# A change to a kernel

A Trainium2 kernel in Tile for eight cores. Each change is traced through the code before it is run; then its result is given, and at the end why.

## The inputs

From the reference program:

~~~python
kernel_name = 'mk_recurrent_d1_jaxref_r8_ce0326'
~~~

The reference program's inputs, by name, type and shape, before any split over the cores:

~~~text
L0_attn_x: bfloat16 [16, 256, 128]
L0_attn_x_r: bfloat16 [1, 1, 128]
L0_attn_x_w: bfloat16 [1, 1, 128]
L0_attn_x_k: bfloat16 [1, 1, 128]
L0_attn_x_v: bfloat16 [1, 1, 128]
L0_attn_x_a: bfloat16 [1, 1, 128]
L0_attn_x_g: bfloat16 [1, 1, 128]
L0_attn_W_r: bfloat16 [128, 128]
L0_attn_W_w: bfloat16 [128, 128]
L0_attn_W_k: bfloat16 [128, 128]
L0_attn_W_v: bfloat16 [128, 128]
L0_attn_W_a: bfloat16 [128, 128]
L0_attn_W_g: bfloat16 [128, 128]
L0_attn_W_out: bfloat16 [128, 128]
L0_attn_b_out: bfloat16 [128]
L0_attn_gn_w: bfloat16 [128]
L0_attn_gn_b: bfloat16 [128]
L0_ffn_Wg: bfloat16 [4, 128, 4]
L0_ffn_bg: bfloat16 [4, 4]
L0_ffn_W1: bfloat16 [4, 128, 512]
L0_ffn_b1: bfloat16 [4, 512]
L0_ffn_W2: bfloat16 [4, 512, 128]
L0_ffn_b2: bfloat16 [4, 128]
~~~

## The kernel

This version passes the check below.

~~~python
import ml_dtypes
import numpy as np
from concourse import mybir
from concourse.libnrt import PhysicalAddress, get_dma_mask_from_physical, logical_to_physical_core_id
A = mybir.AluOpType
F = mybir.ActivationFunctionType
ET = mybir.EngineType
X = mybir.AxisListType.X
bf16 = mybir.dt.bfloat16
f32 = mybir.dt.float32
i32 = mybir.dt.int32
P = 128
T = 4
E = 4
C = 4
R = 4
PRE = "L0_attn_"
FFN = "L0_ffn_"
MIX = ["x_k", "x_w", "x_a", "x_v", "x_r", "x_g"]
WN = ["W_k", "W_w", "W_a", "W_v", "W_r", "W_g", "W_out"]
JK, JW, JA, JV, JR, JG = range(6)
N_WARM = 6
HEAD = [(0, 0, (0, 1)), (0, 0, (2, 3)), (0, 1, (0, 1)), (0, 1, (2, 3))] + [(1, None, (c,)) for c in range(4)]
ITEMS = [
    HEAD
    + [(2, None, (c,)) for c in range(4)]
    + [(3, 0, (0, 1)), (3, 0, (2, 3)), (3, 1, (0, 1)), (3, 1, (2, 3))]
] * 4
ITEMS[3] = ITEMS[3][:14] + [(3, 12, (0, 1, 2, 3)), (3, 13, (0, 1, 2, 3))]
def _tiles(hf):
    return range(T) if hf is None else (hf - 10,) if hf >= 10 else (2 * hf, 2 * hf + 1)
def input_shard_spec():
    return {"L0_attn_x": (("core_a", "core_b", "hbm"), None, None)}
def _bc(ap, dim, n):
    u = ap.unsqueeze(dim)
    shape = list(u.shape)
    shape[dim] = n
    return u.broadcast_to(shape)
def kernel(tc, ins, outs):
    nc = tc.nc
    ident_np = np.eye(P, dtype=np.float32)
    blk = np.kron(np.eye(16, dtype=np.float32), np.full((8, 8), 0.125, np.float32))
    cst_np = np.concatenate([ident_np, ident_np - blk, blk], axis=1).astype(ml_dtypes.bfloat16)
    cst_d = nc.inline_tensor(cst_np, name="cst_tab")
    sel_np = np.zeros((4, 2, 2, 256), np.float32)
    for c in range(C):
        sel_np[c, c // 2, c % 2, :] = 1.0
    sel_d = nc.inline_tensor(sel_np.reshape(4, 1024).astype(ml_dtypes.bfloat16), name="sel_tab")
    sl3_np = np.kron(np.eye(4, dtype=np.float32), np.ones((1, P), np.float32))
    sl3_d = nc.inline_tensor(sl3_np.astype(ml_dtypes.bfloat16), name="sl3_tab")
    exp_np = np.zeros((P, T, P), np.float32)
    for t in range(T):
        for d in range(P):
            exp_np[16 * t + d // 8, t, d] = 1.0
    exp_d = nc.inline_tensor(exp_np.reshape(P, T * P).astype(ml_dtypes.bfloat16), name="exp_tab")
    with (
        tc.sbuf_pool(name="const", bufs=1) as cp,
        tc.sbuf_pool(name="work", bufs=1) as wp,
        tc.sbuf_pool(name="hm", bufs=5) as hp,
        tc.sbuf_pool(name="rt", bufs=2) as rp,
        tc.psum_pool(name="ph", bufs=4) as ph,
        tc.psum_pool(name="py", bufs=2) as py,
        tc.psum_pool(name="pc", bufs=1) as pc,
    ):
        with tc.manual_schedule(engines={ET.PE, ET.Activation, ET.DVE, ET.SP, ET.Pool}):
            res = _body(tc, ins, cst_d, exp_d, sel_d, sl3_d, cp, wp, hp, rp, ph, py, pc)
            _gather(tc, outs[0], res, wp)
def _body(tc, ins, cst_d, exp_d, sel_d, sl3_d, cp, wp, hp, rp, ph, py, pc):
    nc = tc.nc
    v, g, s, pe = nc.vector, nc.gpsimd, nc.scalar, nc.tensor
    x_t = cp.tile([P, T, P], bf16, name="x_t")
    cst = cp.tile([P, 3 * P], bf16, name="cst")
    ident, img, blk8 = cst[:, 0:P], cst[:, P : 2 * P], cst[:, 2 * P : 3 * P]
    w1 = cp.tile([P, E, 512], bf16, name="w1")
    w2 = cp.tile([P, E, C, P], bf16, name="w2")
    vecb = cp.tile([P, P], bf16, name="vecb")
    vecm = cp.tile([P, P], bf16, name="vecm")
    bgp = cp.tile([P, R * E], bf16, name="bgp")
    b2x = cp.tile([P, T, P], bf16, name="b2x")
    b2y = cp.tile([P, T, P], bf16, name="b2y")
    cwa = cp.tile([P, P], bf16, name="cwa")
    ctk = cp.tile([P, T, P], f32, name="ctk")
    bop = cp.tile([P, P], bf16, name="bop")
    wg = cp.tile([P, R, E], bf16, name="wg")
    ones = cp.tile([P, P], bf16, name="ones")
    wz = cp.tile([P, 512], bf16, name="wz")
    sel = cp.tile([P, 2, 512], bf16, name="sel")
    sel3 = cp.tile([P, 512], bf16, name="sel3")
    wt = [cp.tile([P, 1, P], bf16, name=f"wt{j}") for j in range(7)]
    W1, W2 = ins[FFN + "W1"], ins[FFN + "W2"]
    nc.sync.dma_start(out=x_t[:], in_=ins["L0_attn_x"][:, :, :].flatten().rearrange("(p t d) -> p t d", p=P, t=T))
    s.dma_start(out=cst[:], in_=cst_d[:, :])
    v.memset(wz[:], 0.0)
    g.memset(sel3[:], 0.0)
    v.memset(vecb[:], 0.0)
    v.memset(sel[:], 0.0)
    v.memset(b2x[:], 0.0)
    v.memset(bop[:], 0.0)
    v.memset(vecm[:], 0.0)
    s.dma_start(out=vecb[0:16, :], in_=ins[FFN + "b1"][:, :].rearrange("e (c f) -> (e c) f", c=C))
    nc.sync.dma_start(out=sel[0:4, :, :], in_=sel_d[:, :].rearrange("k (j n) -> k j n", j=2))
    nc.sync.dma_start(out=w1[:, 0, :], in_=W1[0, :, :])
    nc.sync.dma_start(out=w2[:, 0, :, :], in_=W2[0, :, :].rearrange("(c f) h -> f c h", c=C))
    nc.sync.dma_start(out=w1[:, 1:4, :], in_=W1[1:4, :, :].rearrange("e h f -> h e f"))
    for e in range(1, E):
        nc.sync.dma_start(out=w2[:, e, :, :], in_=W2[e, :, :].rearrange("(c f) h -> f c h", c=C))
    for j, n in enumerate(MIX[4:] + ["gn_w", "gn_b"]):
        src = ins[PRE + n]
        nc.sync.dma_start(out=vecm[4 + j : 5 + j, :], in_=src[0, :, :] if j < 2 else src[:].unsqueeze(0))
    for j, n in enumerate(WN[0:3]):
        nc.sync.dma_start_transpose(out=wt[j][:], in_=ins[PRE + n][:, :])
    for t in range(T):
        nc.sync.dma_start(out=b2x[4 * t : 4 * t + 4, t, :], in_=ins[FFN + "b2"][:, :])
    for j, n in enumerate(WN[3:]):
        nc.sync.dma_start_transpose(out=wt[3 + j][:], in_=ins[PRE + n][:, :])
    expm = cp.tile([P, T, P], bf16, name="expm")
    nc.sync.dma_start(out=expm[:], in_=exp_d[:, :].rearrange("p (t d) -> p t d", t=T))
    nc.sync.dma_start(out=sel3[12:16, :], in_=sl3_d[:, :])
    nc.sync.dma_start(out=bop[0:1, :], in_=ins[PRE + "b_out"][:].unsqueeze(0))
    g.memset(bgp[:], 0.0)
    g.dma_start(out=wg[:], in_=ins[FFN + "Wg"][:, :, :].rearrange("r h e -> h r e"))
    g.dma_start(out=bgp[0:1, :], in_=ins[FFN + "bg"][:, :].flatten().unsqueeze(0))
    for j, n in enumerate(MIX[:4]):
        g.dma_start(out=vecm[j : j + 1, :], in_=ins[PRE + n][0, :, :])
    eps = cp.tile([P, 1], f32, name="eps")
    v.memset(eps[:], 1e-5)
    v.memset(ones[:], 0.0)
    v.memset(ones[0:1, :], 1.0)
    thr = cp.tile([P, E, E], f32, name="thr")
    v.memset(thr[:], 1e-37)
    for e in range(E):
        if e:
            v.memset(thr[:, e, 0:e], 0.0)
        v.memset(thr[:, e, e : e + 1], 3e38)
    cw_pad = [cp.tile([P, P], bf16, name=f"cwp{i}") for i in range(2)]
    for t_ in cw_pad:
        g.memset(t_[:], 0.0)
    g.memset(cwa[:], 0.0)
    g.memset(b2y[:], 0.0)
    for r in range(R):
        for t in range(T):
            q = 16 * r + 4 * t
            nc.sync.dma_start(out=b2y[q : q + 4, t, :], in_=ins[FFN + "b2"][:, :])
    for i in range(N_WARM):
        hw = ph.tile([P, 512], f32, name="h")
        pe.matmul(hw[:], lhsT=wz[:, 0:P], rhs=wz[:], start=True, stop=True)
    st = wp.tile([P, T, 6], f32, name="st")
    mv = wp.tile([P, T, 2], f32, name="mv")
    sd = wp.tile([P, T], f32, name="sd")
    rs = wp.tile([P, T], f32, name="rs")
    xn = wp.tile([P, T, P], bf16, name="xn")
    curb = pc.tile([P, T, P], f32, name="cur")
    cur = [curb[:, 0:2, :], curb[:, 2:4, :]]
    xseq = wp.tile([P, 2, 257], bf16, name="xseq")
    g.memset(xseq[:, :, 0:1], 0.0)
    def stats(hf):
        for t in (2 * hf, 2 * hf + 1):
            v.bn_stats(out=st[:, t, :], in_=x_t[:, t, :])
        for t in (2 * hf, 2 * hf + 1):
            v.bn_aggr(out=mv[:, t, :], in_=st[:, t, :])
        k = slice(2 * hf, 2 * hf + 2)
        s.activation(out=sd[:, k], in_=mv[:, k, 1], func=F.Sqrt, bias=eps[:])
    def recip(hf):
        k = slice(2 * hf, 2 * hf + 2)
        v.reciprocal(out=rs[:, k], in_=sd[:, k])
    def norm1(t):
        v.tensor_scalar(
            out=xn[:, t, :], in0=x_t[:, t, :], scalar1=mv[:, t, 0:1], scalar2=rs[:, t : t + 1],
            op0=A.subtract, op1=A.mult,
        )
    def normT(t):
        pe.matmul(curb[:, t, :], lhsT=xn[:, t, :], rhs=ident, start=(t == 0), stop=False, skip_group_check=True)
    curTs = {}
    def cast(r, hf):
        if hf == 0:
            curTs[r] = hp.tile([P, T, P], bf16, name="curT", bufs=2)
        v.tensor_copy(curTs[r][:, 2 * hf : 2 * hf + 2, :], cur[hf])
    b1t = cp.tile([P, 16], f32, name="b1t")
    hts, hms, ys = {}, {}, {}
    biased = set()
    def ht():
        return ph.tile([P, 512], f32, name="h")
    def bias1(r, k):
        h = hts[r, k] = ht()
        biased.add((r, k))
        pe.matmul(h[:], lhsT=vecb[:], rhs=sel[:, k % 2, :] if k < 8 else sel3[:], start=True, stop=False, skip_group_check=True)
    def seed(r, k):
        e, hf, cs = ITEMS[r][k]
        h = hts[r, k] = ht()
        biased.add((r, k))
        b = e * C + cs[0]
        n = len(cs)
        v.tensor_copy(h[:].rearrange("f (c n) -> f c n", c=n), _bc(b1t[:, b : b + n], 2, 512 // n))
    def mm1(r, k):
        e, hf, cs = ITEMS[r][k]
        pre_b = (r, k) in biased
        apart = k == 0 and not pre_b
        if not pre_b:
            hts[r, k] = [ht(), ht()] if apart else ht()
        curT = curTs[r]
        for i, c in enumerate(cs):
            h = hts[r, k][i] if apart else hts[r, k]
            if hf is None:
                o, rhs = h[:], curT[:].rearrange("h t p -> h (t p)")
            else:
                tl = _tiles(hf)
                w = P * len(tl)
                o = h[:, 0:w] if apart else h[:, w * i : w * i + w]
                rhs = curT[:, tl[0] : tl[-1] + 1, :].rearrange("h t p -> h (t p)")
            pe.matmul(
                o, lhsT=w1[:, e, c * P : (c + 1) * P], rhs=rhs, start=not pre_b, stop=True, skip_group_check=pre_b
            )
    def act(r, k):
        e, hf, cs = ITEMS[r][k]
        h = hts.pop((r, k))
        hm = hms[r, k] = hp.tile([P, 512], bf16, name="hm")
        if (r, k) in biased:
            s.activation(out=hm[:], in_=h[:], func=F.Gelu_apprx_tanh)
            return
        w = 512 // len(cs)
        for i, c in enumerate(cs):
            s.activation(
                out=hm[:, w * i : w * i + w], in_=h[i][:, 0:w] if isinstance(h, list) else h[:, w * i : w * i + w], func=F.Gelu_apprx_tanh,
                bias=b1t[:, e * C + c : e * C + c + 1],
            )
    def mm2(r, k):
        e, hf, cs = ITEMS[r][k]
        hm = hms.pop((r, k))
        key = (r, e, hf if e == 3 else None)
        fresh = key not in ys
        if fresh:
            ys[key] = pc.tile([P, T, P], f32, name="yt", tag="cur") if hf == 13 else py.tile([P, T, P], f32, name="y")
        y = ys[key]
        tiles = _tiles(hf)
        for i, c in enumerate(cs):
            for j, t in enumerate(tiles):
                col = (len(tiles) * P * i if hf is not None else 0) + j * P
                pe.matmul(
                    y[:, t, :], lhsT=hm[:, col : col + P], rhs=w2[:, e, c, :],
                    start=fresh, stop=(c == C - 1), skip_group_check=True,
                )
                fresh = False
    lgs = {}
    def logits(r, hf):
        if hf == 0:
            lgs[r] = pc.tile([P, T, E], f32, name="lg", tag="m")
            pe.matmul(
                lgs[r][:], lhsT=ones[:], rhs=_bc(bgp[:, r * E : (r + 1) * E], 1, T),
                start=True, stop=False, skip_group_check=True,
            )
        for t in (2 * hf, 2 * hf + 1):
            pe.matmul(
                lgs[r][:, t, :], lhsT=curTs[r][:, t, :], rhs=wg[:, r, :], start=False, stop=(t == T - 1),
                skip_group_check=True,
            )
    rt = {}
    def router1(r):
        l = rp.tile([P, T, E], f32, name="l")
        v.tensor_copy(l[:], lgs.pop(r)[:])
        d = rp.tile([P, T, E, E], f32, name="d")
        v.tensor_tensor(out=d[:], in0=_bc(l[:], 2, E), in1=_bc(l[:], 3, E), op=A.subtract)
        gt = rp.tile([P, T, E * E], f32, name="gt")
        v.tensor_tensor(
            out=gt[:], in0=d[:].rearrange("p t e f -> p t (e f)"),
            in1=_bc(thr[:].rearrange("p e f -> p (e f)"), 1, T), op=A.is_ge,
        )
        rk = rp.tile([P, T, E], f32, name="rk")
        v.tensor_reduce(out=rk[:], in_=gt[:].rearrange("p t (e f) -> p t e f", e=E), axis=X, op=A.add)
        m2 = rp.tile([P, T, E], f32, name="m2")
        v.tensor_scalar(out=m2[:], in0=rk[:], scalar1=1.5, scalar2=0.5, op0=A.is_lt, op1=A.mult)
        ml = rp.tile([P, T, E], f32, name="ml")
        v.tensor_tensor(out=ml[:], in0=m2[:], in1=l[:], op=A.mult)
        sm = rp.tile([P, T], f32, name="sm")
        v.tensor_reduce(out=sm[:], in_=ml[:], axis=X, op=A.add)
        df = rp.tile([P, T, E], f32, name="df")
        v.tensor_tensor(out=df[:], in0=l[:], in1=_bc(sm[:], 2, E), op=A.subtract)
        rt[r] = (df, m2)
    cws = {}
    def router2(r):
        df, m2 = rt.pop(r)
        th = rp.tile([P, T, E], f32, name="th")
        s.activation(out=th[:], in_=df[:], func=F.Tanh)
        cw = cws[r] = rp.tile([P, T, E], f32, name="cw")
        v.scalar_tensor_tensor(out=cw[:], in0=th[:], scalar=1.0, in1=m2[:], op0=A.add, op1=A.mult)
        c16 = cw[:].rearrange("p t e -> p (t e)")
        if r < R - 1:
            v.tensor_copy(cw_pad[r % 2][:, 0 : T * E], c16)
            g.tensor_copy(cwa[:, 16 * r : 16 * r + 16], c16)
        else:
            v.tensor_copy(cwa[:, 16 * r : 16 * r + 16], c16)
    def zmul(r, e, hf=None):
        y = ys.pop((r, e, hf))
        k = slice(0, T) if hf is None else slice(2 * hf, 2 * hf + 2)
        z = rp.tile([P, T, P], bf16, name="z", bufs=4)
        v.tensor_tensor(out=z[:, k, :], in0=y[:, k, :], in1=_bc(cws[r][:, k, e], 2, P), op=A.mult)
        return z
    def add(a, b):
        o = rp.tile([P, T, P], bf16, name="a2", bufs=3)
        v.tensor_tensor(out=o[:], in0=a[:], in1=b[:], op=A.add)
        return o
    def tr_acc(hf, z):
        for t in (2 * hf, 2 * hf + 1):
            pe.matmul(
                curb[:, t, :], lhsT=z[:, t, :], rhs=ident, start=False, stop=False, skip_group_check=True
            )
    cwt = {}
    def cwT(r):
        p = pc.tile([P, P], f32, name="cwtp", tag="m")
        pe.matmul(p[:], lhsT=(cw_pad[r % 2] if r < R - 1 else cwa)[:], rhs=ident, start=True, stop=True)
        o = cwt[r] = rp.tile([P, P], bf16, name="cwt")
        v.tensor_copy(o[:], p[:])
    def b2acc(r, hf):
        for t in (2 * hf, 2 * hf + 1):
            pe.matmul(
                curb[:, t, :], lhsT=b2x[:, t, :], rhs=cwt[r][:], start=False, stop=False, skip_group_check=True
            )
    M = {}
    def xcopy(hf):
        for t in (2 * hf, 2 * hf + 1):
            g.tensor_copy(xseq[:, :, 1 + t : 257 : 4], curTs[0][:, t, :].rearrange("h (s p) -> h s p", s=2))
    xms = {}
    def xdiff():
        xx = M["xx"] = wp.tile([P, 512], bf16, name="xx")
        g.tensor_tensor(
            out=xx[:].rearrange("d (s n) -> d s n", s=2), in0=xseq[:, :, 0:256], in1=xseq[:, :, 1:257], op=A.subtract
        )
    def xmix(a, b):
        for j in range(a, b):
            xm0 = wp.tile([P, 512], bf16, name="xmt", bufs=6)
            v.tensor_scalar(out=xm0[:], in0=M["xx"][:], scalar1=M["vt"][:, j : j + 1], scalar2=None, op0=A.mult)
            xm = xms[j] = wp.tile([P, 512], bf16, name=f"xm{j}")
            g.tensor_tensor(
                out=xm[:].rearrange("d (s n) -> d s n", s=2), in0=xm0[:].rearrange("d (s n) -> d s n", s=2),
                in1=xseq[:, :, 1:257], op=A.add,
            )
    def vecs():
        vtm = pc.tile([P, P], bf16, name="vtm", tag="m")
        pe.transpose(vtm[:], vecm[:], ident)
        vt = M["vt"] = cp.tile([P, 8], f32, name="vt")
        v.tensor_copy(vt[:, 0:6], vtm[:, 0:6])
        v.tensor_scalar(out=vt[:, 6:8], in0=vtm[:, 6:8], scalar1=0.25, scalar2=None, op0=A.mult)
        xmix(0, 3)
    bo2 = wp.tile([P, P], bf16, name="bo2")
    def proj(j, pt):
        pe.matmul(pt[:], lhsT=wt[j][:, 0, :], rhs=xms[j][:], start=True, stop=True)
        return pt
    def ptanh(name, pt, scale, dt_):
        o = M[name] = wp.tile([P, 512], dt_, name=name)
        s.activation(out=o[:], in_=pt[:], func=F.Tanh, scale=scale)
    def vproj():
        pt = proj(JV, pc.tile([P, 512], f32, name="vpj", tag="m"))
        uv = M["uv"] = wp.tile([P, 512], f32, name="uv")
        v.scalar_tensor_tensor(out=uv[:], in0=pt[:], scalar=0.25, in1=M["kk"][:], op0=A.mult, op1=A.mult)
    def ucalc():
        u = M["u"] = wp.tile([P, 512], f32, name="u")
        v.scalar_tensor_tensor(out=u[:], in0=M["ta"][:], scalar=1.0, in1=M["uv"][:], op0=A.add, op1=A.mult)
    def decay():
        dec = M["dec"] = wp.tile([P, 2, 256], f32, name="dec")
        v.tensor_scalar(
            out=dec[:].rearrange("d s n -> d (s n)"), in0=M["tw"][:], scalar1=-0.5, scalar2=0.5, op0=A.mult, op1=A.add
        )
        v.memset(dec[:, :, 0:1], 0.0)
    def scan():
        sc = M["sc"] = wp.tile([P, 512], f32, name="sc")
        v.tensor_tensor_scan(
            out=sc[:], data0=M["dec"][:].rearrange("d s n -> d (s n)"), data1=M["u"][:], initial=0.0,
            op0=A.mult, op1=A.add,
        )
    def mcalc():
        m = M["m"] = wp.tile([P, 512], bf16, name="m")
        v.scalar_tensor_tensor(out=m[:], in0=M["tr"][:], scalar=1.0, in1=M["sc"][:], op0=A.add, op1=A.mult)
    def mcenter():
        mcp = pc.tile([P, 512], f32, name="mcp", tag="m")
        pe.matmul(mcp[:], lhsT=img, rhs=M["m"][:], start=True, stop=True)
        mc = M["mc"] = wp.tile([P, 512], bf16, name="mc")
        v.tensor_copy(mc[:], mcp[:])
        sq = M["sq"] = wp.tile([P, 512], bf16, name="sq")
        v.tensor_tensor(out=sq[:], in0=mc[:], in1=mc[:], op=A.mult)
    def var():
        vp = pc.tile([P, T, 16], f32, name="vp", tag="m")
        for t in range(T):
            pe.matmul(
                vp[:, t, :], lhsT=M["sq"][:, P * t : P * t + P], rhs=blk8[:, 0:P:8], start=(t == 0), stop=(t == T - 1),
                skip_group_check=True,
            )
        ve = wp.tile([P, 64], f32, name="ve")
        v.tensor_scalar(
            out=ve[:], in0=vp[:].rearrange("p t g -> p (t g)"), scalar1=0.00064, scalar2=None, op0=A.add
        )
        hi = wp.tile([P, 64], i32, name="hi")
        v.tensor_scalar(out=hi[:], in0=ve[:].bitcast(i32), scalar1=1, scalar2=None, op0=A.logical_shift_right)
        y0 = wp.tile([P, 64], f32, name="y0")
        v.tensor_scalar(
            out=y0[:].bitcast(i32), in0=hi[:], scalar1=-1.0, scalar2=float(0x5F3759DF), op0=A.mult, op1=A.add
        )
        M["ve"], M["y0"] = ve, y0
        newton(0)
        newton(1)
    def newton(it):
        y0, ve = M["y0"], M["ve"]
        q1 = wp.tile([P, 64], f32, name="q1")
        g.tensor_tensor(out=q1[:], in0=y0[:], in1=y0[:], op=A.mult)
        q2 = wp.tile([P, 64], f32, name="q2")
        g.tensor_tensor(out=q2[:], in0=q1[:], in1=ve[:], op=A.mult)
        q3 = wp.tile([P, 64], f32, name="q3")
        g.tensor_scalar(out=q3[:], in0=q2[:], scalar1=-0.5, scalar2=1.5, op0=A.mult, op1=A.add)
        y1 = M["y0"] = wp.tile([P, 64], f32, name="y1")
        out = y1[:] if it == 0 else rpad[:, 0:64]
        g.tensor_tensor(out=out, in0=q3[:], in1=y0[:], op=A.mult)
    rpad = wp.tile([P, P], bf16, name="rpad")
    g.memset(rpad[:], 0.0)
    rtT = wp.tile([P, P], bf16, name="rtT")
    def rsT():
        rp_ = pc.tile([P, P], bf16, name="rsp", tag="m")
        pe.transpose(rp_[:], rpad[:], ident)
        v.tensor_copy(rtT[:], rp_[:])
    def rexp():
        re_ = M["re"] = pc.tile([P, T, P], f32, name="rexp", tag="m")
        for t in range(T):
            pe.matmul(
                re_[:, t, :], lhsT=expm[:, t, :], rhs=rtT[:], start=(t == 0), stop=(t == T - 1), skip_group_check=True
            )
    def gnorm():
        mn = wp.tile([P, 512], bf16, name="mn")
        v.tensor_tensor(out=mn[:], in0=M["re"][:].rearrange("d t p -> d (t p)"), in1=M["mc"][:], op=A.mult)
        mn2 = M["mn2"] = wp.tile([P, 512], bf16, name="mn2")
        g.tensor_scalar(
            out=mn2[:], in0=mn[:], scalar1=M["vt"][:, 6:7], scalar2=M["vt"][:, 7:8], op0=A.mult, op1=A.add
        )
    def gate():
        q = M["q"] = wp.tile([P, 512], bf16, name="q")
        v.scalar_tensor_tensor(out=q[:], in0=M["tg"][:], scalar=1.0, in1=M["mn2"][:], op0=A.add, op1=A.mult)
    def wout():
        sp = pc.tile([P, T, P], f32, name="sp", tag="m")
        pe.matmul(sp[:], lhsT=ones[:], rhs=_bc(bo2[:], 1, T), start=True, stop=False, skip_group_check=True)
        for t in range(T):
            pe.matmul(
                sp[:, t, :], lhsT=M["q"][:, t:512:4], rhs=wt[6][:, 0, :], start=False, stop=(t == T - 1),
                skip_group_check=True,
            )
        M["s2"] = sp
    def misc0():
        v.tensor_scalar(out=bo2[:], in0=bop[:], scalar1=0.5, scalar2=None, op0=A.mult)
    hooks = {
        (0, 4): [vecs],
        (0, 7): [lambda: xmix(3, 6)],
        (1, 1): [misc0, decay],
        (1, 5): [vproj, ucalc],
        (1, 8): [scan],
        (2, 1): [mcenter],
        (2, 3): [var],
        (2, 11): [rsT],
        (3, 2): [rexp],
        (3, 4): [gnorm],
        (3, 5): [gate],
    }
    boundary = {
        0: [(JK, "kk", 1.0, f32), (JW, "tw", 0.5, f32), (JA, "ta", 0.5, f32)],
        1: [(JR, "tr", 0.5, bf16)],
        2: [(JG, "tg", 0.5, bf16)],
    }
    cwt_at = {0: 7, 1: 7, 2: 8, 3: 6}
    stats(0)
    stats(1)
    vtb = pc.tile([P, P], bf16, name="vtb", tag="m")
    pe.transpose(vtb[:], vecb[:], ident)
    bias1(0, 0)
    bias1(0, 1)
    recip(0)
    norm1(0)
    norm1(1)
    normT(0)
    normT(1)
    v.tensor_copy(b1t[:], vtb[:, 0:16])
    recip(1)
    norm1(2)
    cast(0, 0)
    norm1(3)
    mm1(0, 0)
    normT(2)
    normT(3)
    cast(0, 1)
    mm1(0, 1)
    bias1(0, 2)
    bias1(0, 3)
    mm1(0, 2)
    mm1(0, 3)
    logits(0, 0)
    logits(0, 1)
    xcopy(0)
    xcopy(1)
    xdiff()
    router1(0)
    fin = wp.tile([P, T, P], bf16, name="fin")
    pre1 = wp.tile([P, T, P], f32, name="pre1")
    pre2 = wp.tile([P, T, P], f32, name="pre2")
    res = wp.tile([P, T, P], bf16, name="res")
    thf = wp.tile([P, T, P], bf16, name="thf")
    vv = wp.tile([P, T, P], bf16, name="vv")
    tv = wp.tile([P, T, P], bf16, name="tv")
    def finish1(hf):
        y = ys.pop((R - 1, 3, hf))
        for t in _tiles(hf):
            v.scalar_tensor_tensor(
                out=fin[:, t, :], in0=y[:, t, :], scalar=cws[R - 1][:, t, 3:4], in1=pre2[:, t, :], op0=A.mult, op1=A.add
            )
    def fvv(hf, s2):
        k = slice(2 * hf, 2 * hf + 2)
        v.tensor_tensor(out=vv[:, k, :], in0=fin[:, k, :], in1=s2, op=A.mult)
    def ftanh(q):
        s.activation(out=thf[:, q, :], in_=fin[:, q, :], func=F.Tanh, scale=0.5)
    def fres(hf):
        k = slice(2 * hf, 2 * hf + 2)
        v.scalar_tensor_tensor(
            out=tv[:, k, :], in0=thf[:, k, :], scalar=1.0, in1=vv[:, k, :], op0=A.add, op1=A.mult
        )
        v.tensor_tensor(out=res[:, k, :], in0=tv[:, k, :], in1=x_t[:, k, :], op=A.add)
    def fp_b2():
        fp = M["fp"] = pc.tile([P, T, P], f32, name="finp", tag="cur")
        for t in range(T):
            pe.matmul(
                fp[:, t, :], lhsT=cwt[R - 1][:], rhs=b2y[:, t, :], start=(t == 0), stop=(t == T - 1), skip_group_check=True
            )
    for r in range(R):
        last = r == R - 1
        nb = boundary.get(r, ())
        pts = []
        def more_proj(n):
            while len(pts) < min(n, len(nb)):
                pts.append(proj(nb[len(pts)][0], ht()))
        for k in range(16):
            act(r, k)
            if k == (6 if r == 0 else 4):
                router2(r)
            mm2(r, k)
            if k + 4 < 16:
                if not last or k + 4 < 14:
                    mm1(r, k + 4)
            if last and k == 10:
                seed(r, k + 4)
            if last and k == 11:
                bias1(r, 15)
            if last and k in (11, 12):
                mm1(r, k + 3)
            if last and k == 12:
                wout()
            if k == (6 if r == 0 else 5):
                z0 = zmul(r, 0)
                if last:
                    z0c = wp.tile([P, T, P], f32, name="z0c")
                    g.tensor_tensor(out=z0c[:], in0=ctk[:], in1=z0[:], op=A.add)
            if k == cwt_at[r]:
                cwT(r)
            if last and k == 8:
                fp_b2()
            if k == 7:
                z1 = zmul(r, 1)
                if not last:
                    acc = rp.tile([P, T, P], bf16, name="a1", bufs=2)
                    (g if r == 1 else v).tensor_tensor(out=acc[:], in0=z0[:], in1=z1[:], op=A.add)
            if last and k == 7:
                zz = wp.tile([P, T, P], f32, name="zz")
                g.tensor_tensor(out=zz[:], in0=z0c[:], in1=z1[:], op=A.add)
            if last and k == 11:
                v.tensor_tensor(out=pre1[:], in0=M["fp"][:], in1=zz[:], op=A.add)
                y = ys.pop((r, 2, None))
                for t in range(T):
                    v.scalar_tensor_tensor(
                        out=pre2[:, t, :], in0=y[:, t, :], scalar=cws[r][:, t, 2:3], in1=pre1[:, t, :],
                        op0=A.mult, op1=A.add,
                    )
            if k == 11 and not last:
                y2 = ys.pop((r, 2, None))
                z2 = rp.tile([P, T, P], bf16, name="z", bufs=4)
                a2 = rp.tile([P, T, P], bf16, name="a2", bufs=2)
                def z2mul(k):
                    v.tensor_tensor(
                        out=z2[:, k, :], in0=y2[:, k, :], in1=_bc(cws[r][:, k, 2], 2, P), op=A.mult
                    )
                def a2add(k):
                    v.tensor_tensor(out=a2[:, k, :], in0=acc[:, k, :], in1=z2[:, k, :], op=A.add)
                z2mul(slice(0, 2))
                a2add(slice(0, 2))
            if not last:
                if k == 13:
                    b2acc(r, 0)
                    b2acc(r, 1)
                    more_proj(2)
                    z3a = zmul(r, 3, 0)
                    z2mul(slice(2, 4))
                    tr_acc(0, a2)
                    tr_acc(0, z3a)
                    cast(r + 1, 0)
                    a2add(slice(2, 4))
                if k == 15:
                    more_proj(3)
                    for pt, (j, name, sc_, dt_) in zip(pts, nb):
                        ptanh(name, pt, sc_, dt_)
                    z3b = zmul(r, 3, 1)
                    mm1(r + 1, 0)
                    tr_acc(1, a2)
                    tr_acc(1, z3b)
                    cast(r + 1, 1)
                    mm1(r + 1, 1)
                    logits(r + 1, 0)
                    bias1(r + 1, 2)
                    mm1(r + 1, 2)
                    logits(r + 1, 1)
                    if r == 0:
                        bias1(r + 1, 3)
                    mm1(r + 1, 3)
                    g.tensor_tensor(out=ctk[:], in0=(xn if r == 0 else ctk)[:], in1=a2[:], op=A.add)
                    for hf, z3 in ((0, z3a), (1, z3b)):
                        q = slice(2 * hf, 2 * hf + 2)
                        g.tensor_tensor(out=ctk[:, q, :], in0=ctk[:, q, :], in1=z3[:, q, :], op=A.add)
                    if r == 1:
                        mcalc()
                    router1(r + 1)
            else:
                if k == 13:
                    finish1(0)
                    fvv(0, M["s2"][:, 0:2, :])
                if k == 14:
                    finish1(12)
                if k == 15:
                    s2b = wp.tile([P, 2, P], bf16, name="s2b")
                    s.copy(out=s2b[:], in_=M["s2"][:, 2:4, :])
                    ftanh(slice(0, 2))
                    ftanh(slice(2, 3))
                    finish1(13)
                    ftanh(slice(3, 4))
                    fres(0)
                    fvv(1, s2b[:])
                    fres(1)
            for f in hooks.get((r, k), ()):
                f()
    return res
def _gather(tc, out, res, wp):
    nc = tc.nc
    every = wp.tile([P, 8, T, P], bf16, name="every")
    ov = out[:, :, :].flatten().rearrange("(r p t d) -> p r t d", r=8, p=P, t=T)
    near, far = slice(1, 4), slice(4, 8)
    with tc.collective(replica_groups=[list(range(8))], shared_outs=[every[:]], sems=4) as cc:
        for arm in tc.SwitchCoreId([ET.Pool, ET.SP]):
            rank = arm.logical % 8
            base = arm.logical - rank
            phys = [logical_to_physical_core_id(base + r, arm.node_id_4) for r in range(8)]
            masks = [get_dma_mask_from_physical(phys[r], phys[0]) for r in range(8)]
            if rank == 0:
                cc.wait_entry_barrier(synchronizes=[every[:]])
            for hf in range(2):
                k = slice(2 * hf, 2 * hf + 2)
                if rank == 0:
                    nc.sync.dma_start(out=ov[:, 0, k, :], in_=res[:, k, :])
                    for gi, grp in enumerate((near, far)):
                        n = sum(bin(m).count("1") for m in masks[grp])
                        cc.wait_inc(cc.sems[2 * hf + gi], n, acquire=[every[:, grp, k, :]])
                        nc.sync.dma_start(out=ov[:, grp, k, :], in_=every[:, grp, k, :])
                else:
                    pa = PhysicalAddress.from_phys(phys[0], node_id=arm.node_id_4)
                    cc.remote_dma(
                        every[:, rank, k, :], res[:, k, :], remote_sem=cc.sems[2 * hf + (rank >= 4)], pid=pa.pnc,
                        routing_id=pa.rid, dma_engine_mask=masks[rank],
                    )
~~~

## The check

Each version is built for the chip and then run in the instruction-level simulator with its race detector on. The run must end, and the outputs must be finite and agree with the reference within bounds. A version can fail by a data race, a semaphore race, a deadlock, NaN or inf, wrong values, a read of memory that it has not written, or a refusal by the build. The simulator fills memory that was never written with NaN and refuses most reads of bytes that still belong to an earlier tile. Tile gives a tile its slot at its first write; tiles of one tag take their slots in the order in which the code first writes them, while other ready work may be reordered; a deadlock over slots is found when the kernel is built.

## Change 1, to the kernel above

~~~diff
--- before.py
+++ after.py
@@ -229,7 +229,7 @@
         key = (r, e, hf if e == 3 else None)
         fresh = key not in ys
         if fresh:
-            ys[key] = pc.tile([P, T, P], f32, name="yt", tag="cur") if hf == 13 else py.tile([P, T, P], f32, name="y")
+            ys[key] = pc.tile([P, T, P], f32, name="yt", tag="cur") if hf == 12 else ph.tile([P, T, P], f32, name="h") if hf == 13 else py.tile([P, T, P], f32, name="y")
         y = ys[key]
         tiles = _tiles(hf)
         for i, c in enumerate(cs):
@@ -451,8 +451,8 @@
         (2, 3): [var],
         (2, 11): [rsT],
         (3, 2): [rexp],
-        (3, 4): [gnorm],
-        (3, 5): [gate],
+        (3, 5): [gnorm],
+        (3, 7): [gate],
     }
     boundary = {
         0: [(JK, "kk", 1.0, f32), (JW, "tw", 0.5, f32), (JA, "ta", 0.5, f32)],
@@ -542,7 +542,7 @@
                 bias1(r, 15)
             if last and k in (11, 12):
                 mm1(r, k + 3)
-            if last and k == 12:
+            if last and k == 13:
                 wout()
             if k == (6 if r == 0 else 5):
                 z0 = zmul(r, 0)
@@ -619,18 +619,19 @@
             else:
                 if k == 13:
                     finish1(0)
-                    fvv(0, M["s2"][:, 0:2, :])
                 if k == 14:
                     finish1(12)
                 if k == 15:
-                    s2b = wp.tile([P, 2, P], bf16, name="s2b")
-                    s.copy(out=s2b[:], in_=M["s2"][:, 2:4, :])
+                    s2 = wp.tile([P, T, P], bf16, name="s2")
+                    s.copy(out=s2[:, 0:2, :], in_=M["s2"][:, 0:2, :])
                     ftanh(slice(0, 2))
+                    s.copy(out=s2[:, 2:4, :], in_=M["s2"][:, 2:4, :])
+                    fvv(0, s2[:, 0:2, :])
                     ftanh(slice(2, 3))
+                    fres(0)
                     finish1(13)
                     ftanh(slice(3, 4))
-                    fres(0)
-                    fvv(1, s2b[:])
+                    fvv(1, s2[:, 2:4, :])
                     fres(1)
             for f in hooks.get((r, k), ()):
                 f()
~~~

### Trace

1. The hunks in order.
 - `mm2`: for `hf == 12` (round 3, item 14) y moves from `py` tag "y" to `pc` tag "cur". For `hf == 13` (item 15) it moves from "cur" to `ph` name "h".
 - `hooks`: `gnorm` goes from (3,4) to (3,5) and `gate` from (3,5) to (3,7). They touch `M["re"]` (tag "m"), `mn`, `mn2`, `q`.
 - `wout()` goes from k = 12 to k = 13; it allocates `sp` under tag "m".
 - Tail: `fvv(0, ...)` leaves k = 13. `s2b` [P,2,P] becomes `s2` [P,4,P] bf16, filled by two ScalarE copies. `fvv(0)` and `fres(0)` now sit before `finish1(13)`.

2. PSUM capacity: does the new "h" tile add a bank? The warm-up `hw` and `ht()` both use `name="h"` although their variables differ (`hw`, unnamed return), and the passing kernel holds 4 + 2 + 2 tags = 8 banks, so the name is the tag. [P,4,P] f32 is 4·128·4 = 2048 bytes, the same as [P,512] f32. The tag keeps four one-bank slots; the total stays 8 banks.

3. Tag "cur", one slot. First writes in order are `curb`, `finp` (`fp_b2` at r = 3, k = 8), then `yt`, now at k = 14 by `mm2(3, 14)`. Is `finp` still live then? Its only reader is `v.tensor_tensor(out=pre1[:], in0=M["fp"][:], in1=zz[:], ...)` at k = 11. That needs `zz` (Pool, k = 7), from `z0c` (k = 5) and `z1` (k = 7). None of these needs PE work of k = 14 or later, so the slot comes free and the PE wait ends. `curb` went to `finp` exactly as before.

4. Tag "h", four slots. Round 3 allocations at the end: item 12 at k = 8, item 13 at k = 9, item 14 by `seed` at k = 10, item 15 by `bias1(r, 15)` at k = 11, then the new y at `mm2(3, 15)`. Could the fifth wait on something behind it? The tile four back is item 12, whose reader is `act(3, 12)`, already earlier on ScalarE. `act(3, 13)` frees another, and `act(3, 14)` a third. `more_proj` takes none, since `boundary` has no key 3. The y tile also follows `act(3, 15)` by data, through `hms.pop`. No cycle exists.

5. Contents of these two tiles. `_tiles(12)` is (2,), `_tiles(13)` is (3,). With cs = (0,1,2,3), `mm2` issues four matmuls into `y[:, 2, :]` or `y[:, 3, :]`, start True only on the first, stop at c = 3. Column is 128·i: 0, 128, 256, 384 of `hm`, matching `mm1`'s w = 128. The Trainium skill's PSUM page says a first matmul clears the whole 2 KiB bank's bits for its quadrants; each tile owns its bank and holds one group, so no other partial sum is lost. `finish1(12)` reads t = 2 only and `finish1(13)` t = 3 only, the written parts; the stale rest is never read. Keys (3,3,12) and (3,3,13) match the pops.

6. Tag "y", two slots: round 3 now has (3,0), (3,1), (3,2) and (3,3,0). The last, at k = 12, needs the slot of (3,1), read by `zmul(3, 1)` at k = 7. One user fewer; closed.

7. Tag "m", one slot, is where the moved hooks could jam. Order in round 3: `rexp` at the end of k = 2, `cwtp` by `cwT(3)` at k = 6, `sp` at k = 13. Does `gnorm` still read `re` before `cwtp` claims the bank? Hooks run at the end of the iteration, so `gnorm` is emitted at the end of k = 5, ahead of `cwT(3)`. On DVE it follows `zmul(3, 0)`, which needs y of items 0 to 3 and `cws[3]` from `router2` at k = 4. PE at k = 6 waits for a DVE read that depends only on earlier PE work. Had it moved one more place it would have come after; at k = 5 the margin holds.

8. `gate` at k = 7 reads `M["tg"]` (boundary of r = 2) and `M["mn2"]`. `mn2` is on Pool after `z0c`, before `zz`; its inputs are `mn` and `vt`. `z0c` needs `ctk` and `z0`, both earlier. `q` is written at the end of k = 7, and `wout` reads it at k = 13. `bo2`, `ones` and `wt[6]` are written long before. The dict keys (3,2), (3,5), (3,7) are distinct, so neither hook is overwritten.

9. `wout` at k = 13 comes after `mm2(3, 13)`. Does any line read `M["s2"]` before? The removed `fvv(0, M["s2"]...)` was the only k = 13 reader; both remaining reads are the copies at k = 15. `cwtp` was read by `v.tensor_copy(o[:], p[:])` at k = 6, so the slot is free.

10. Tail, per engine. ScalarE: gelu of item 15, copy s2[0:2], tanh(0:2), copy s2[2:4], tanh(2:3), tanh(3:4). DVE: `finish1(0)`, `finish1(12)`, `fvv(0)`, `fres(0)`, `finish1(13)`, `fvv(1)`, `fres(1)`. Is there a loop of waits? `fvv(0)` needs the first copy; `fres(0)` needs tanh(0:2), which needs `finish1(0)`. tanh(2:3) needs `finish1(12)`, done at k = 14 on DVE. `finish1(13)` needs PE's `mm2(3, 15)`, which needs the gelu at the head of ScalarE's list. tanh(3:4) waits for `finish1(13)`, and `fres(1)` for that tanh. Every edge points backward.

11. Bytes: `s2` halves 0:2 and 2:4 are both written before `fvv(0)` and `fvv(1)` read them; `fin`, `thf`, `vv`, `tv` rows are complete before each use: thf 0,1 for `fres(0)`, 2,3 for `fres(1)`. ScalarE may read PSUM at fp32 and write bf16 to SBUF. PSUM collisions: at k = 15 ScalarE reads `sp`, DVE reads `yt` or the new "h" tile, PE writes that "h" tile; separate banks, and dependencies order writer and reader. The SBUF growth is 512 bytes per partition.

12. Values: s2 for tiles 0 and 1 is now rounded to bf16 before the product, as tiles 2 and 3 were already; `vv` is bf16 anyway. The rounding is of the order the check allowed for the other half. The gather still reads `res` after `fres`.

13. No fault was found. The riskiest new access is the claim of the "m" slot by `cwtp` at k = 6 against the later `gnorm`; it is closed by the `(3, 5)` hook running at the end of k = 5. Next is item 15's y in "h", closed by `act(3, 12)` freeing its slot. The forecast is a pass.

Verdict before the run: it passes the check (chance of passing: 93 in 100).

### Result

The version passed the check.

## Why change 1 passed

A near version deadlocked:

~~~text
concourse.bass_interp.DeadlockException: Deadlock detected!
Tile cwtp_1132 (needed by I-1133, InstMatmult from kernel.py::309) is waiting for a slot of tag 'm' of pool 'pc' (bufs=1); all of that tag's slots are held by rexp_1092.
If the tiles on a line above must be live at the same time, raise bufs= for their tag or give some of them another tag.
Core 0, ins I-1135, InstTensorCopy from kernel.py::311 deadlocked waiting for instruction I-1133, InstMatmult from kernel.py::309 to complete in instruction I-1135
Core 0, ins I-1137, InstTensorTensor from kernel.py::425 deadlocked waiting for instruction I-1135, InstTensorCopy from kernel.py::311 to start in instruction I-1137
[cut]
~~~

From that version to this one:

~~~diff
--- before.py
+++ after.py
@@ -460,5 +460,5 @@
         2: [(JG, "tg", 0.5, bf16)],
     }
-    cwt_at = {0: 7, 1: 7, 2: 8, 3: 5}
+    cwt_at = {0: 7, 1: 7, 2: 8, 3: 6}
     stats(0)
     stats(1)
~~~

The place most easily broken is tag "m" of pool `pc`, which has one slot (`bufs=1`). `rexp` takes it at the end of k = 2 in round 3. Its only reader is the multiply in `gnorm` with `in0=M["re"]`, and until that read the slot is not released.

The change moves `gnorm` to `(3, 5)`, and hooks run at the end of their iteration. With `cwt_at` giving `3: 6`, `cwT(3)` is emitted one iteration later. DVE thus meets the multiply before the copy `v.tensor_copy(o[:], p[:])`, so the slot comes free and the `cwtp` matmul can go.

The near version has `3: 5`. There `if k == cwt_at[r]: cwT(r)` runs inside k = 5, before the hooks. The message fits: `cwtp_1132` waits for the slot held by `rexp_1092`, copy I-1135 waits for matmul I-1133, and I-1137, likely the `gnorm` multiply, waits for I-1135 to start. The deciding rule, from the message and the code, is that, where `tc.manual_schedule` fixes an engine's order, the only read freeing a one-slot tag must not be issued, on the same engine, behind an instruction that waits for that tag's next tile.

The moved h, y and "cur" tiles and the tail do not close such a loop.

On a chip. No chip run of this version is shown, and a pass in the simulator leaves that open.

The trace in hindsight. The forecast was right. Step 7 decided it: it placed `gnorm` at the end of k = 5 ahead of `cwT(3)` at k = 6, and noted that one more place would put it after. The near version reaches the same reversal by moving `cwT` earlier instead.

The recount agrees: 4 + 2 + 2 = 8 banks, columns 0, 128, 256 and 384, and SBUF growth of 512 bytes. The result settles steps 4 and 10 on deadlock, and step 12's rounding against the check's bounds. No step rested on left-out lines.

To carry over. When, under `tc.manual_schedule`, a hook that reads a one-slot PSUM tile is moved, or the next tile of that tag is, check that the freeing read is still issued before any instruction on the same engine that waits for the next tile, counting that hooks run at the end of the iteration.
